# A change to a kernel

A Trainium2 kernel in raw Bass. Each change is traced through the code before it is run; then its result is given, and at the end why.

## The inputs

The reference program's inputs, by name, type and shape:

~~~text
x: float32 [3125, 128]
src: int32 [50000]
dst: int32 [50000]
L0_gnn_gate_w: float32 [256, 1]
L0_gnn_gate_b: float32 [1]
L1_gnn_Wl: float32 [2, 128, 512]
L1_gnn_bl: float32 [2, 512]
L1_gnn_Wr: float32 [2, 128, 512]
L1_gnn_br: float32 [2, 512]
L1_gnn_att: float32 [2, 4, 128]
L1_gnn_bias: float32 [2, 128]
L1_gnn_ln_g: float32 [2, 128]
L1_gnn_ln_b: float32 [2, 128]
L3_gnn_W_self1: float32 [128, 128]
L3_gnn_W_neigh1: float32 [128, 128]
L3_gnn_b1: float32 [128]
L3_gnn_W_self2: float32 [128, 128]
L3_gnn_W_neigh2: float32 [128, 128]
L3_gnn_b2: float32 [128]
~~~

## The kernel

This version passes the check below. Parts that the changes do not touch are left out, as marked.

~~~python
from contextlib import ExitStack, contextmanager
import concourse.bass as bass
from concourse import mybir
F32 = mybir.dt.float32
BF16 = mybir.dt.bfloat16
U16 = mybir.dt.uint16
I32 = mybir.dt.int32
ALU = mybir.AluOpType
ACT = mybir.ActivationFunctionType
P = 128
N = 3125
E = 50000
C = 128
H = 4
LAYERS = 2
NODE_TILES = -(-N // P)
NODES_FULL = N // P
NODES_REST = N - NODES_FULL * P
EDGE_TILES = -(-E // P)
EDGES_FULL = E // P
EDGES_REST = E - EDGES_FULL * P
EDGE_BLOCKS = -(-EDGE_TILES // P)
SLOT_BLOCKS = 4
GROUP = 8
WIDE = 16
HALF = GROUP // 2
SLOTS = -(-(EDGE_TILES + NODE_TILES - 1) // (2 * WIDE)) * 2 * WIDE
SB = SLOTS // SLOT_BLOCKS
ITERS = SLOTS // GROUP
# ... lines 30 to 35 stand in the diff
ACC_BANKS = -(-(SIDE + NODE_TILES * (H + 1)) // BANK)
W_SHIFT = 3
W_NODES = 1 << W_SHIFT
WINDOWS = -(-N // W_NODES)
W_COLS = NODE_TILES * W_NODES
SPARE = 4
WSLOTS = -(-(EDGE_TILES + WINDOWS) // 16) * 16
NEG = -1e30
LN_EPS = 1e-5
SLOPE = 0.2
L0_EPS = 0.1
assert SLOTS % SLOT_BLOCKS == 0 and SB <= P and ACC_BANKS < BANKS and SLOTS >= EDGE_TILES + NODE_TILES - 1
# ... lines 48 to 50 left out
def fresh(nc, name):
    return f"{name}_{nc.next_id()}"
def linker(engine, sem):
    count = [0]
    def link(ins):
        count[0] += 1
        ins.then_inc(sem, 1)
        engine.wait_ge(sem, count[0])
    return link
@contextmanager
def phase(nc, **counts):
    s, every = {}, []
    for name, n in counts.items():
        handles = [nc.alloc_semaphore(name=fresh(nc, name)) for _ in range(n or 1)]
        every += handles
        s[name] = handles if n else handles[0]
    with nc.Block() as block:
        yield block, s
    nc.clear_and_free_semaphores(every)
    nc.all_engine_barrier()
def make_slots(nc, c, src, dst, rel_rows, dst_line):
    with ExitStack() as ctx:
        def sb(name, shape, dt=F32):
            return ctx.enter_context(nc.sbuf_tensor(fresh(nc, name), shape, dt))
# ... lines 75 to 84 left out
        first = sb("first", [P, EDGE_BLOCKS])
# ... lines 86 to 102 left out
        ps = ctx.enter_context(nc.psum_tensor(fresh(nc, "slot_ps"), [P, BANKS * BANK], F32))
        PRE, SRC, DST, TIL, USE, REL, ROW, BRK = (k * BANK for k in range(BANKS))
        with phase(nc, pads=0, loads=0, iotas=0, vec=0, pe=0, row_parts=0, rows_out=0, rows_back=0) as (block, s):
            @block.gpsimd
            def _(pool):
                link = linker(pool, s["iotas"])
                link(nc.gpsimd.iota(slot_no[:, :], [[1, SLOTS]], base=0, channel_multiplier=0,
                                    allow_small_or_imprecise_dtypes=True))
                link(nc.gpsimd.iota(tile_id[:, :], [[P, EDGE_BLOCKS]], base=0, channel_multiplier=1,
                                    allow_small_or_imprecise_dtypes=True))
                link(nc.gpsimd.memset(outside[:, :], -5.0))
# ... lines 114 to 236 left out
def norm_relu(nc, c, x, out, gain=None, shift=None, dot=None):
    ACT_TILES = 10
    with ExitStack() as ctx:
# ... lines 240 to 244 left out
        if dot is not None:
            prod = ctx.enter_context(nc.sbuf_tensor(fresh(nc, "prod"), [P, C], F32))
        with phase(nc, stats=0, var=0, std=0, scaled=0, shifted=0, rows=0, vec=0) as (block, s):
            @block.vector
            def _(dve):
# ... lines 250 to 276 left out
                nc.vector.tensor_scalar(mine, mine, 0.0, None, ALU.max).then_inc(s["rows"], 1)
                if dot is not None:
                    dve.wait_ge(s["rows"], 1 + ACT_TILES)
                    for k in range(2):
                        for t in range(NODE_TILES):
                            link(nc.vector.scalar_tensor_tensor(
                                out=prod[:, :], in0=out[:, t, :], scalar=1.0, in1=dot[0][:, k * C:(k + 1) * C],
                                op0=ALU.mult, op1=ALU.mult,
                                accum_out=dot[2][:, t:t + 1] if k else dot[1][:, t, C:C + 1]))
            @block.scalar
            def _(act):
                act.wait_ge(s["vec"], 1)
                nc.scalar.activation(std[:, :], std[:, :], ACT.Sqrt).then_inc(s["std"], 1)
                if gain is not None:
                    for t in range(0, NODE_TILES, 5):
                        act.wait_ge(s["shifted"], t + 5)
                        nc.scalar.activation(out[:, t:t + 5, :], out[:, t:t + 5, :], ACT.Relu)
                    return
                act.wait_ge(s["vec"], 3)
                for t in range(ACT_TILES):
                    nc.scalar.activation(out[:, t, :], x[:, t, :], ACT.Relu, bias=bias[:, t:t + 1],
                                         scale=rstd[:, t:t + 1]).then_inc(s["rows"], 1)
def first_indices(nc, c, idx_ready, group):
    n = group // 2
    for half in range(2):
        nc.vector.tensor_copy(c.idx_now[:, half * n:(half + 1) * n],
                              c.idx[:, half * n:(half + 1) * n]).then_inc(idx_ready[half], 1)
def gather_rows(nc, c, pool, rows, table, s, filled=None):
    group = rows.shape[1]
    n = group // 2
    with pool.Fori(0, SLOTS // group) as i:
        for u in range(group):
            half = u // n
# ... lines 310 to 312 left out
            elif filled is not None:
                pool.wait_ge(filled, group * i + u + 1 + HALF)
            if filled is not None or u % n == 0:
                pool.sem_inc(s["let_go"], 1)
            nc.gpsimd.indirect_dma_start(
                out=rows[:, u, :], out_offset=None, in_=table,
                in_offset=bass.IndirectOffsetOnAxis(ap=c.idx_now[:, u:u + 1], axis=0),
                compute_op=ALU.bypass if filled is None else ALU.add).then_inc(s["gathered"][u], 16)
def next_indices(nc, c, copy, i, half, idx_ready, group):
    n = group // 2
    copy(c.idx_now[:, half * n:(half + 1) * n],
         c.idx[:, bass.ds((i + 1) * group + half * n, n)]).then_inc(idx_ready[half], 1)
# ... lines 325 to 330 left out
        last = nc.tensor.matmul(acc[:, b * BANK:(b + 1) * BANK], c.zeros[:, 0:P], c.zeros[:, :], start=True, stop=True)
    return last
def spread_rows(sp, rel_rows, spread, s, group):
    n = group // 2
    def load(first_slot, half):
        sp.dma_start(spread[:, half, :], bass.AP(rel_rows.tensor, (first_slot + half * n) * P,
                                                 [[0, P], [1, n * P]])).then_inc(s["spread"][half], 16)
    for half in range(2):
        load(0, half)
    with sp.Fori(0, SLOTS // group) as i:
        for half in range(2):
            sp.wait_ge(s["hot_t"], 2 * i + 1 + half)
            load((i + 1) * group, half)
    for half in range(2):
        sp.wait_ge(s["spread"][half], 16 * (SLOTS // group + 1))
def gat_weights(nc, c, g, layer, Wl, Wr, bl, br, att, bias, ln_g, ln_b):
    with nc.sbuf_tensor(fresh(nc, "prod_w"), [P, C], F32) as prod, nc.sbuf_tensor(fresh(nc, "bl_all"), [P, HC], F32) as bl_all:
        with phase(nc, loads=0, vec=0) as (block, s):
            @block.sync
            def _(sp):
                sp.dma_start(g.w[0][:, 0:HC], Wl[layer, :, :]).then_inc(s["loads"], 16)
                sp.dma_start(g.w[1][:, 0:HC], Wr[layer, :, :]).then_inc(s["loads"], 16)
                sp.dma_start(g.att[:, :], rows_of(att, layer * HC, HC)).then_inc(s["loads"], 16)
                sp.dma_start(bl_all[:, :], rows_of(bl, layer * HC, HC)).then_inc(s["loads"], 16)
                sp.dma_start(g.b_sum[:, 0:HC], rows_of(br, layer * HC, HC)).then_inc(s["loads"], 16)
                sp.dma_start(g.b_out[:, :], rows_of(bias, layer * C, C)).then_inc(s["loads"], 16)
                sp.dma_start(g.gain[:, :], rows_of(ln_g, layer * C, C)).then_inc(s["loads"], 16)
                sp.dma_start(g.shift[:, :], rows_of(ln_b, layer * C, C)).then_inc(s["loads"], 16)
            @block.vector
            def _(dve):
                link = linker(dve, s["vec"])
                dve.wait_ge(s["loads"], 8 * 16)
                link(nc.vector.tensor_tensor(out=g.b_sum[:, 0:HC], in0=g.b_sum[:, 0:HC], in1=bl_all[:, :], op=ALU.add))
                for m in (g.w[0], g.w[1], g.b_sum):
                    for h in range(H):
                        link(nc.vector.scalar_tensor_tensor(
                            out=prod[:, :], in0=m[:, h * C:(h + 1) * C], scalar=SLOPE, in1=g.att[:, h * C:(h + 1) * C],
                            op0=ALU.mult, op1=ALU.mult, accum_out=m[:, HC + h:HC + h + 1]))
                for h in range(H):
                    link(nc.vector.scalar_tensor_tensor(out=g.b_out[:, :], in0=bl_all[:, h * C:(h + 1) * C],
                                                        scalar=1.0 / H, in1=g.b_out[:, :], op0=ALU.mult, op1=ALU.add))
def gat_tables(nc, c, g, h, xl_table):
    U = 5
# ... lines 374 to 382 stand in the diff
                    nc.tensor.transpose(ps[:, TURNED, t % 2, 0:P], h[:, t, :], c.ident[:, :]).then_inc(s["turned"], 1)
                turn(0)
                for t in range(NODE_TILES):
                    if t + 1 < NODE_TILES:
                        turn(t + 1)
                    pe.wait_ge(s["h_t"], t + 1)
                    if t >= 2:
                        pe.wait_ge(s["xl"], t - 1)
                        pe.wait_ge(s["xr"], t - 1)
                    nc.tensor.matmul(ps[:, LEFT, t % 2, :], h_t[:, t % 2, :], g.w[0][:, 0:HC], start=True, stop=True)
                    nc.tensor.matmul(ps[:, RIGHT, t % 2, :], h_t[:, t % 2, :], g.w[1][:, 0:HC], start=True, stop=True)
                    for k in range(2):
                        last = nc.tensor.matmul(ps[:, LINEAR, t % 2, k * H:(k + 1) * H], h_t[:, t % 2, :],
                                                g.w[k][:, HC:XLW], start=True, stop=True)
                    last.then_inc(s["proj"], 1)
            @block.scalar
            def _(act):
                def take_turned(t):
                    act.wait_ge(s["turned"], t + 1)
# ... lines 402 to 454 stand in the diff
                                              in1=g.att[:, h * C:(h + 1) * C], op0=ALU.max, op1=ALU.mult,
                                              accum_out=part[:, h:h + 1])
    return last
# ... lines 458 to 472 stand in the diff
            @block.tensor
            def _(pe):
                with pe.Fori(0, ITERS) as i:
                    tiles = load_tiles(nc, c, i, GROUP)
# ... lines 477 to 535 stand in the diff
        return ap.rearrange("r (b h e) -> r b h e", b=SLOT_BLOCKS, h=H)
    def over_heads(brk):
        return brk.unsqueeze(2).to_broadcast([SB, SLOT_BLOCKS, H, P])
    er, es, run, more, brk_f, brk_b = (part(k) for k in range(6))
    with ExitStack() as ctx:
        carry = ctx.enter_context(nc.sbuf_tensor(fresh(nc, "carry"), [SB, SLOT_BLOCKS * H], F32))
        ends = ctx.enter_context(nc.sbuf_tensor(fresh(nc, "ends"), [SB, SLOT_BLOCKS * H], F32))
        over = ctx.enter_context(nc.sbuf_tensor(fresh(nc, "over"), [H, SLOTS + 2], F32))
        slot_keep = ctx.enter_context(nc.sbuf_tensor(fresh(nc, "slot_keep"), [H, SLOTS], F32))
        ps = ctx.enter_context(nc.psum_tensor(fresh(nc, "soft_ps"), [P, BANKS * BANK], F32))
        with phase(nc, masked=0, turned=0, rows=0, ends=0, slots=0, over=0, carried=0, pick=0, ex=0, vec=0, breaks=0,
                   alpha=0, back=0) as (block, s):
            @block.tensor
            def _(pe):
                for n, e in enumerate((c.e, c.e_self)):
                    if n == 0:
                        pe.wait_ge(s["masked"], 1)
                    for b in range(SLOT_BLOCKS):
                        for h in range(H):
                            at = n * ROWS + (b * H + h) * P
                            last = nc.tensor.transpose(ps[0:SB, at:at + P], e[:, b * SB:(b + 1) * SB, h], c.ident[:, :])
                    last.then_inc(s["turned"], 1)
                pe.wait_ge(s["rows"], 2)
# ... lines 559 to 571 left out
                for h in range(H):
                    for b in range(SLOT_BLOCKS):
                        at = (2 + h) * BANK + b * SB
# ... lines 575 to 578 left out
            def _(act):
                nc.scalar.copy(split(brk_f), over_heads(c.brk_before[:, :, :])).then_inc(s["breaks"], 1)
                nc.scalar.copy(split(brk_b), over_heads(c.brk_after[:, :, :])).then_inc(s["breaks"], 1)
                for n, to in enumerate((er, es)):
                    act.wait_ge(s["turned"], n + 1)
                    nc.scalar.copy(to, ps[0:SB, n * ROWS:(n + 1) * ROWS]).then_inc(s["rows"], 1)
# ... lines 585 to 591 left out
            def _(dve):
# ... lines 593 to 626 left out
                dve.wait_ge(s["rows"], 2)
# ... lines 628 to 630 left out
                nc.vector.tensor_tensor(out=er, in0=er, in1=run, op=ALU.subtract).then_inc(s["pick"], 1)
                nc.vector.tensor_tensor(out=es, in0=es, in1=run, op=ALU.subtract).then_inc(s["pick"], 1)
# ... lines 633 to 635 left out
                scan(2, er, brk_f, None, False, total=True)
                scan(3, run, brk_b, c.open_to_end[:, :, :], True)
                link(nc.vector.tensor_tensor(out=run, in0=run, in1=es, op=ALU.add))
                link(nc.vector.reciprocal(run, run))
                nc.vector.tensor_tensor(out=es, in0=er, in1=run, op=ALU.mult)\
                  .then_inc(s["alpha"], 1)
def gat_messages(nc, c, g, xl_table, h, inv_deg):
    HOTS = 4
    with ExitStack() as ctx:
        hot = ctx.enter_context(nc.sbuf_tensor(fresh(nc, "hot_a"), [P, HOTS, H, P], F32))
        plain = ctx.enter_context(nc.sbuf_tensor(fresh(nc, "plain"), [P, 2, HALF, P], F32))
# ... lines 647 to 653 stand in the diff
            @block.scalar
            def _(act):
                with act.Fori(0, ITERS) as i:
                    for half in range(2):
                        for u in range(half * HALF, (half + 1) * HALF):
                            act.wait_ge(s["gathered"][u], 16 * i + 16)
                        next_indices(nc, c, nc.scalar.copy, i, half, s["idx_ready"], GROUP)
            @block.vector
            def _(dve):
                first_indices(nc, c, s["idx_ready"], GROUP)
                dve.sem_inc(s["used"], GROUP)
                dve.sem_inc(s["hot"], GROUP)
                nc.vector.memset(c.e[:, :, H:H + 1], 1.0)
                with dve.Fori(0, ITERS) as i:
                    for u in range(GROUP):
                        half, r = u // HALF, u % HALF
                        if r == 0:
                            dve.wait_ge(s["used"], GROUP * i + u + HALF)
                            dve.wait_ge(s["hot"], GROUP * i + u + HALF)
                            nc.vector.tensor_tensor(
                                out=plain[:, half, :, :], in0=c.iota[:, :].unsqueeze(1).to_broadcast([P, HALF, P]),
                                in1=c.rel[:, bass.ds(i * GROUP + u, HALF)].unsqueeze(2).to_broadcast([P, HALF, P]),
                                op=ALU.is_equal).then_inc(s["plain"], 1)
                            dve.wait_ge(s["plain"], 2 * i + half + 1)
                        dve.wait_ge(s["used"], GROUP * i + u + 1 + GROUP - HOTS)
                        nc.vector.tensor_tensor(
# ... lines 680 to 682 left out
                            .to_broadcast([P, H, P]), op=ALU.mult).then_inc(s["hot"], 1)
            @block.tensor
            def _(pe):
                clear_sums(nc, c, acc).then_inc(s["cleared"], 1)
                pe.wait_ge(s["cleared"], 1)
                with pe.Fori(0, ITERS) as i:
                    tiles = load_tiles(nc, c, i, GROUP)
                    for u in range(GROUP):
                        pe.wait_ge(s["hot"], GROUP * i + u + 1 + GROUP)
                        pe.wait_ge(s["gathered"][u], 16 * i + 16)
# ... lines 693 to 696 left out
                        nc.tensor.matmul(acc[:, bass.ds(tiles[u] * (H + 1) + SIDE, H + 1)], plain[:, u // HALF, u % HALF, :],
                                         c.e[:, bass.ds(i * GROUP + u, 1), :].rearrange("p a h -> p (a h)"),
                                         start=False, stop=False, skip_group_check=True).then_inc(s["used"], 1)
        with phase(nc, vec=0, mixed=0) as (block, s):
            @block.vector
            def _(dve):
                link = linker(dve, s["vec"])
                side = acc[:, SIDE:SIDE + NODE_TILES * (H + 1)].rearrange("p (t k) -> p t k", k=H + 1)
# ... lines 705 to 722 left out
def window_slots(nc, c, src, dst, lo, key, bank, place):
    HALF_W = WSLOTS // 2
    with ExitStack() as ctx:
        def sb(name, shape, dt=F32):
            return ctx.enter_context(nc.sbuf_tensor(fresh(nc, name), shape, dt))
# ... lines 728 to 740 left out
        first = sb("w_first", [P, EDGE_BLOCKS])
# ... lines 742 to 752 left out
        ps = ctx.enter_context(nc.psum_tensor(fresh(nc, "win_ps"), [P, 4, 2, BANK], F32))
        LO, HI, DST, WIN = range(4)
        with phase(nc, pads=0, loads=0, iotas=0, vec=0, pe=0) as (block, s):
            @block.gpsimd
            def _(pool):
                link = linker(pool, s["iotas"])
                link(nc.gpsimd.iota(slot_no[:, :], [[1, WSLOTS]], base=0, channel_multiplier=0,
                                    allow_small_or_imprecise_dtypes=True))
                link(nc.gpsimd.iota(tile_id[:, :], [[P, EDGE_BLOCKS]], base=0, channel_multiplier=1,
                                    allow_small_or_imprecise_dtypes=True))
# ... lines 763 to 849 left out
            def _(act):
                act.wait_ge(s["pe"], 2)
                nc.scalar.copy(lo[:, :].rearrange("p (k s) -> p k s", k=2), ps[:, LO, :, 0:HALF_W])
# ... lines 853 to 868 left out
def count_edges(nc, c, lo, key, bank, place, counts):
    G = 16
    HOTS = 8
    QUAD = 4
    LEAD = BANKS - 2
    with ExitStack() as ctx:
# ... lines 875 to 877 left out
        ps = ctx.enter_context(nc.psum_tensor(fresh(nc, "count_ps"), [P, BANKS * BANK], F32))
# ... lines 879 to 882 left out
        with phase(nc, numbers=0, cleared=0, hot=0, added=0, taken=0) as (block, s):
            @block.gpsimd
            def _(pool):
                nc.gpsimd.iota(numbers[:, :], [[1, W_COLS]], base=0, channel_multiplier=0,
                               allow_small_or_imprecise_dtypes=True).then_inc(s["numbers"], 1)
# ... lines 888 to 890 left out
                dve.sem_inc(s["added"], HOTS)
# ... lines 892 to 901 left out
            def _(pe):
# ... lines 903 to 907 left out
                with pe.Fori(0, WSLOTS // G) as i:
                    now = load(bank, 0, i, mybir.EngineType.PE, (BANKS - 1) * BANK)
# ... lines 910 to 921 left out
            def _(act):
                act.sem_inc(s["taken"], LEAD)
                flat = counts[:, :, :].rearrange("p w c -> p (w c)")
                with act.Fori(0, WSLOTS // G) as i:
                    before = load(bank, BANKS - 1, i, mybir.EngineType.Activation, (BANKS - 1) * BANK)
                    to = load(place, 0, i, mybir.EngineType.Activation, (WINDOWS + SPARE) * W_COLS)
# ... lines 928 to 936 left out
def gate_row(nc, c, h_wide, node_gate, gate_b, gate_src, v_line):
    with nc.sbuf_tensor(fresh(nc, "v_rows"), [NODE_TILES, P], F32) as v_rows, \
            nc.psum_tensor(fresh(nc, "v_ps"), [NODE_TILES, P], F32) as ps:
        with phase(nc, turned=0, copied=0, stored=0) as (block, s):
            @block.tensor
            def _(pe):
                nc.tensor.transpose(ps[:, :], node_gate[:, :], c.ident[:, :]).then_inc(s["turned"], 1)
            @block.vector
            def _(dve):
                nc.vector.tensor_scalar(gate_src[:, :], h_wide[:, :, C], gate_b, None, ALU.add)
                dve.wait_ge(s["turned"], 1)
                nc.vector.tensor_copy(v_rows[:, :], ps[:, :]).then_inc(s["copied"], 1)
            @block.sync
            def _(sp):
                sp.wait_ge(s["copied"], 1)
                sp.dma_start(v_line.rearrange("(t p) -> t p", p=P), v_rows[:, :]).then_inc(s["stored"], 16)
                sp.wait_ge(s["stored"], 16)
def gated_layer(nc, c, counts, counts_line, work, inv, gate_src, v_line, x, h):
    chunks = chunks_of_windows()
    T = BANK // P
    BUFS = 4
    FIRST = 8
    with ExitStack() as ctx:
        wgt = ctx.enter_context(nc.sbuf_tensor(fresh(nc, "wgt"), [P, BUFS, BANK], F32))
        total_v = ctx.enter_context(nc.sbuf_tensor(fresh(nc, "total_v"), [P, BANK], F32))
        v_all, total, sum_t = (work[:, k, :, :] for k in range(3))
        ps = ctx.enter_context(nc.psum_tensor(fresh(nc, "gated_ps"), [P, 3, 2, BANK], F32))
# ... lines 964 to 978 left out
        with phase(nc, v=2, saved=0, tanh=0, exp=0, wgt=0, used=0, added=0, added_v=0, sum_t=0, prod=0, res=0, vec=0)\
                as (block, s):
            @block.sync
            def _(sp):
                for q, (low, size) in enumerate(chunks):
                    if q >= 2:
                        sp.wait_ge(s["tanh"], step(q - 1, 0))
                    sp.dma_start(v_all[:, q % 2, 0:size * W_NODES], rows_of(v_line, low * W_NODES, size * W_NODES))\
                      .then_inc(s["v"][q % 2], 16)
                    sp.dma_start(counts_line[:, low:low + size, :], counts[:, 1 + low:1 + low + size, :])\
                      .then_inc(s["saved"], 16)
                sp.wait_ge(s["saved"], 16 * len(chunks))
# ... lines 991 to 1020 left out
                        nc.gpsimd.tensor_copy(to, wgt[:, n % BUFS, 0:width(n)]).then_inc(s["added"], 1)
# ... lines 1022 to 1052 left out
            def _(dve):
# ... lines 1054 to 1062 left out
                def result(q):
                    tiles = tiles_of(q)
                    own = inv[:, tiles[0]:tiles[-1] + 1]
# ... lines 1066 to 1075 left out
                for q, (low, size) in enumerate(chunks):
                    for k in range(NODE_TILES):
# ... lines 1078 to 1083 left out
                        if by_vector(n):
                            to = total_v[:, 0:width(n)]
# ... lines 1086 to 1101 left out
def dense_layer(nc, c, counts, work, h, inv_deg, x, sage=None, table=None, counts_line=None):
    chunks = chunks_of_windows()
    T = BANK // P
    BUFS = 4
    with ExitStack() as ctx:
        cnt = ctx.enter_context(nc.sbuf_tensor(fresh(nc, "cnt"), [P, BUFS, BANK], F32))
        sum_t, h_t, res = (work[:, k, :, :] for k in range(3))
        ps = ctx.enter_context(nc.psum_tensor(fresh(nc, "dense_ps"), [P, 4, 2, BANK], F32))
# ... lines 1110 to 1114 left out
        with phase(nc, cast_a=0, cast_d=0, used=0, summed=0, sum_t=0, turned=0, h_t=0, prod=0, vec=0, res=0,
                   stored=2, restored=len(chunks)) as (block, s):
# ... lines 1117 to 1126 left out
            def _(pe):
# ... lines 1128 to 1134 left out
                def finish(q):
# ... lines 1136 to 1140 left out
                    for t in tiles_of(q):
                        at = slice(t % T * P, (t % T + 1) * P)
# ... lines 1143 to 1187 left out
            def _(dve):
                link = linker(dve, s["vec"])
                def result(q):
                    tiles = tiles_of(q)
# ... lines 1192 to 1212 left out
                    else:
                        to = x[:, tiles[0]:tiles[-1] + 1, :]
# ... lines 1215 to 1223 left out
            def _(sp):
# ... lines 1225 to 1228 left out
                if table is not None:
                    for q in range(len(chunks)):
                        tiles = tiles_of(q)
# ... lines 1232 to 1237 left out
def graph_layers(nc, x_in, src, dst, gate_w, gate_b, Wl, bl, Wr, br, att, bias, ln_g, ln_b,
# ... lines 1239 to 1246 left out
    with ExitStack() as ctx, ExitStack() as early:
        def sb(name, shape, dt=F32, within=ctx):
            return within.enter_context(nc.sbuf_tensor(fresh(nc, name), shape, dt))
# ... lines 1250 to 1255 left out
        class c:
            iota = sb("iota", [P, P])
            part = sb("part", [P, 1])
            ident = sb("ident", [P, P])
            ones = sb("ones", [P, P])
            zeros = sb("zeros", [P, BANK], BF16)
        with phase(nc, clear=0, loads=0) as (block, s):
            @block.vector
            def _(dve):
                nc.vector.memset(x[:, :, :], 0.0).then_inc(s["clear"], 1)
            @block.sync
            def _(sp):
                sp.wait_ge(s["clear"], 1)
                sp.dma_start(x[:, 0:NODES_FULL, :], x_in[0:NODES_FULL * P, :].rearrange("(t p) c -> p t c", p=P))\
                  .then_inc(s["loads"], 16)
                sp.dma_start(x[0:NODES_REST, NODES_FULL, :], x_in[NODES_FULL * P:N, :]).then_inc(s["loads"], 16)
                for ap, to in zip((W_self1, W_neigh1, W_self2, W_neigh2), weights):
                    sp.dma_start(to[:, :], ap).then_inc(s["loads"], 16)
                for ap, to in zip((b1, b2), biases):
                    sp.dma_start(to[:, :], rows_of(ap, 0, C)).then_inc(s["loads"], 16)
                sp.wait_ge(s["loads"], 8 * 16)
        with phase(nc, iotas=0) as (block, s):
            @block.gpsimd
            def _(pool):
                link = linker(pool, s["iotas"])
                link(nc.gpsimd.iota(c.iota[:, :], [[1, P]], base=0, channel_multiplier=0,
                                    allow_small_or_imprecise_dtypes=True))
                link(nc.gpsimd.iota(c.part[:, :], [[1, 1]], base=0, channel_multiplier=1,
                                    allow_small_or_imprecise_dtypes=True))
            @block.vector
            def _(dve):
                nc.vector.memset(c.ones[:, :], 1.0)
                nc.vector.memset(c.zeros[:, :], 0.0)
                dve.wait_ge(s["iotas"], 2)
                nc.vector.tensor_scalar(c.ident[:, :], c.iota[:, :], c.part[:, 0:1], None, ALU.is_equal)
        assert E < 1 << 16
        with ExitStack() as part:
# ... lines 1293 to 1295 left out
            flat = tables[:, :, :].rearrange("p k s -> p (k s)")
# ... lines 1297 to 1302 left out
            with ExitStack() as inner:
# ... lines 1304 to 1306 left out
                with phase(nc, loads=0) as (block, s):
                    @block.sync
                    def _(sp):
                        sp.dma_start(gate_w_all[:, :], rows_of(gate_w, 0, 2 * C)).then_inc(s["loads"], 16)
                        sp.dma_start(gate_b_all[:, :], rows_of(gate_b, 0, 1)).then_inc(s["loads"], 16)
                        sp.wait_ge(s["loads"], 32)
# ... lines 1313 to 1315 left out
        c.rel = sb("rel", [P, SLOTS], within=early)
        c.idx = sb("idx", [P, SLOTS + WIDE], I32, within=early)
        c.idx_now = sb("idx_now", [P, WIDE], I32, within=early)
        c.slot_tile = sb("slot_tile", [1, SLOTS], I32, within=early)
        c.valid = sb("valid", [P, SLOTS], within=early)
        c.invalid_neg = sb("invalid_neg", [P, SLOTS], within=early)
        c.brk_before = sb("brk_before", [SB, SLOT_BLOCKS, P], within=early)
        c.brk_after = sb("brk_after", [SB, SLOT_BLOCKS, P], within=early)
        c.open_from_start = sb("open_from_start", [SB, SLOT_BLOCKS, P], within=early)
        c.open_to_end = sb("open_to_end", [SB, SLOT_BLOCKS, P], within=early)
        c.slot_brk = sb("slot_brk", [H, 2, SLOTS], within=early)
        make_slots(nc, c, src, dst, rel_rows, dst_line)
        norm_relu(nc, c, x, h)
        with ExitStack() as part:
            c.rows = sb("rows", [P, GROUP, XRW], within=part)
# ... lines 1331 to 1338 stand in the diff
                b_out = sb("b_out", [P, C], within=part)
                gain = sb("gain", [P, C], within=part)
                shift = sb("shift_ln", [P, C], within=part)
            for layer in range(LAYERS):
# ... lines 1343 to 1349 stand in the diff
            @block.vector
            def _(dve):
                nc.vector.tensor_tensor(out=x[:, :, :], in0=x[:, :, :], in1=h[:, :, :], op=ALU.add)
        early.close()
        work = sb("work", [P, 3, 2, BANK])
        counts = sb("counts", [P, 1 + WINDOWS, W_COLS], U16)
        norm_relu(nc, c, x, h)
        dense_layer(nc, c, counts, work, h, inv_deg, x, counts_line=counts_line)
        norm_relu(nc, c, x, h)
        for k in range(2):
            dense_layer(nc, c, counts, work, h, inv_deg, x,
                        sage=(weights[2 * k][:, :], weights[2 * k + 1][:, :], biases[k][:, :]),
                        table=h_table if k == 0 else None)
            with phase(nc, moved=0) as (block, s):
                @block.sync
                def _(sp):
                    if k == 0:
                        sp.dma_start(h[:, :, :], h_table.rearrange("(t p) c -> p t c", p=P)).then_inc(s["moved"], 16)
                        sp.wait_ge(s["moved"], 16)
                    else:
                        sp.dma_start(out[0:NODES_FULL * P, :].rearrange("(t p) c -> p t c", p=P),
                                     x[:, 0:NODES_FULL, :]).then_inc(s["moved"], 16)
                        sp.dma_start(out[NODES_FULL * P:N, :], x[0:NODES_REST, NODES_FULL, :])\
                          .then_inc(s["moved"], 16)
                        sp.wait_ge(s["moved"], 32)
# ... lines 1375 to 1391 left out
~~~

## The check

Each version is built for the chip and then run in the instruction-level simulator with its race detector on. The run must end, and the outputs must be finite and agree with the reference within bounds. A version can fail by a data race, a semaphore race, a deadlock, NaN or inf, wrong values, a read of memory that it has not written, or a refusal by the build. The simulator fills memory that was never written with NaN and refuses most reads of bytes that still belong to an earlier tile.

## Change 1, to the kernel above

~~~diff
--- before.py
+++ after.py
@@ -30,6 +30,10 @@
 HC = H * C
 XLW = HC + H
 XRW = HC + 2 * H
+XRH = XRW // 2
+HALF_C = HC // 2
+PARTS = 3
+RING = 4
 SIDE = NODE_TILES * C
 BANK = 512
 BANKS = 8
@@ -374,9 +378,20 @@
     with ExitStack() as ctx:
         h_t = ctx.enter_context(nc.sbuf_tensor(fresh(nc, "h_t"), [P, 2, P], F32))
         part = ctx.enter_context(nc.sbuf_tensor(fresh(nc, "self_part"), [P, NODE_TILES, H], F32))
+        own = ctx.enter_context(nc.sbuf_tensor(fresh(nc, "self_e"), [P, NODE_TILES, H], F32))
+        lin_r = ctx.enter_context(nc.sbuf_tensor(fresh(nc, "lin_r"), [P, NODE_TILES, H], F32))
+        lin_l = ctx.enter_context(nc.sbuf_tensor(fresh(nc, "lin_l"), [P, NODE_TILES, H], F32))
+        xl = ctx.enter_context(nc.sbuf_tensor(fresh(nc, "xl_ring"), [P, RING, XLW], F32))
+        xr = ctx.enter_context(nc.sbuf_tensor(fresh(nc, "xr_ring"), [P, RING, XRW], F32))
+        left = ctx.enter_context(nc.sbuf_tensor(fresh(nc, "left_over"), [P, RING, XRW], F32))
         ps = ctx.enter_context(nc.psum_tensor(fresh(nc, "tab_ps"), [P, 4, 2, BANK], F32))
         TURNED, LEFT, RIGHT, LINEAR = range(4)
-        with phase(nc, turned=0, h_t=0, proj=0, xl=0, xr=0, lin=0, z=0, parts=0, z_used=0, stored=0) as (block, s):
+        def in_halves(ap):
+            return ap.rearrange("p (k w) -> p k w", k=2)
+        def right_halves(t):
+            return in_halves(xr[:, t % RING, :])[:, :, 0:HALF_C]
+        with phase(nc, turned=0, h_t=0, proj=0, xl=0, xr=0, lin=0, z=0, parts=0, z_used=0, stored=RING, gap=0,
+                   first=0, left=0, second=0, third=0) as (block, s):
             @block.tensor
             def _(pe):
                 def turn(t):
@@ -402,53 +417,92 @@
                     if t >= 2:
                         act.wait_ge(s["proj"], t - 1)
                     nc.scalar.copy(h_t[:, t % 2, :], ps[:, TURNED, t % 2, 0:P]).then_inc(s["h_t"], 1)
+                def second_part(t):
+                    act.wait_ge(s["left"], t + 1)
+                    nc.scalar.copy(g.xr3[:, t, 1, :], left[:, t % RING, :]).then_inc(s["second"], 1)
+                LAG = 2
                 take_turned(0)
                 for t in range(NODE_TILES):
                     if t + 1 < NODE_TILES:
                         take_turned(t + 1)
                     act.wait_ge(s["proj"], t + 1)
-                    nc.scalar.copy(g.xl[:, t, 0:HC], ps[:, LEFT, t % 2, :]).then_inc(s["xl"], 1)
+                    if t >= RING:
+                        act.wait_ge(s["stored"][t % RING], 16 * (t // RING))
+                        act.wait_ge(s["z"], t - RING + 1)
+                    nc.scalar.copy(xl[:, t % RING, 0:HC], ps[:, LEFT, t % 2, :]).then_inc(s["xl"], 1)
+                    act.wait_ge(s["xr"], t + 1)
+                    nc.scalar.copy(g.xr3[:, t, 0, :], xr[:, t % RING, :]).then_inc(s["first"], 1)
+                    if t >= LAG:
+                        second_part(t - LAG)
+                for t in range(NODE_TILES - LAG, NODE_TILES):
+                    second_part(t)
             @block.gpsimd
             def _(pool):
                 for t in range(NODE_TILES):
                     pool.wait_ge(s["xl"], t + 1)
                     pool.wait_ge(s["xr"], t + 1)
                     pool.wait_ge(s["z_used"], t + 1)
-                    nc.gpsimd.tensor_tensor(out=c.rows[:, t % U, 0:HC], in0=g.xl[:, t, 0:HC], in1=g.xr[:, t, 0:HC],
-                                            op=ALU.add).then_inc(s["z"], 1)
+                    nc.gpsimd.tensor_tensor(out=in_halves(c.rows[:, t % U, 0:HC]), in0=in_halves(xl[:, t % RING, 0:HC]),
+                                            in1=right_halves(t), op=ALU.add).then_inc(s["z"], 1)
+                    pool.wait_ge(s["first"], t + 1)
+                    if t >= RING:
+                        pool.wait_ge(s["second"], t - RING + 1)
+                        pool.wait_ge(s["third"], t - RING + 1)
+                    nc.gpsimd.tensor_tensor(out=left[:, t % RING, :], in0=xr[:, t % RING, :], in1=g.xr3[:, t, 0, :],
+                                            op=ALU.subtract).then_inc(s["left"], 1)
             @block.vector
             def _(dve):
                 def scores_of(t):
                     dve.wait_ge(s["z"], t + 1)
                     relu_scores(nc, g, c.rows[:, t % U, :], part[:, t, :]).then_inc(s["z_used"], 1)
+                def third_part(t):
+                    dve.wait_ge(s["second"], t + 1)
+                    nc.vector.tensor_tensor(out=g.xr3[:, t, 2, :], in0=left[:, t % RING, :], in1=g.xr3[:, t, 1, :],
+                                            op=ALU.subtract).then_inc(s["third"], 1)
                 dve.sem_inc(s["z_used"], U)
+                nc.vector.memset(xr[:, :, HALF_C:XRH], 0.0).then_inc(s["gap"], 1)
+                dve.wait_ge(s["gap"], 1)
                 LAG = 2
                 for t in range(NODE_TILES):
                     dve.wait_ge(s["proj"], t + 1)
-                    nc.vector.tensor_copy(g.xl[:, t, HC:XLW], ps[:, LINEAR, t % 2, 0:H]).then_inc(s["lin"], 1)
-                    nc.vector.tensor_tensor(out=g.xr[:, t, HC:XLW], in0=ps[:, LINEAR, t % 2, H:2 * H],
+                    if t >= RING:
+                        dve.wait_ge(s["stored"][t % RING], 16 * (t // RING))
+                        dve.wait_ge(s["left"], t - RING + 1)
+                    nc.vector.tensor_copy(xl[:, t % RING, HC:XLW], ps[:, LINEAR, t % 2, 0:H]).then_inc(s["lin"], 1)
+                    nc.vector.tensor_copy(lin_l[:, t, :], ps[:, LINEAR, t % 2, 0:H])
+                    nc.vector.tensor_tensor(out=lin_r[:, t, :], in0=ps[:, LINEAR, t % 2, H:2 * H],
                                             in1=g.b_sum[:, HC:XLW], op=ALU.add)
-                    nc.vector.tensor_tensor(out=g.xr[:, t, 0:HC], in0=ps[:, RIGHT, t % 2, :],
-                                            in1=g.b_sum[:, 0:HC], op=ALU.add).then_inc(s["xr"], 1)
+                    nc.vector.tensor_tensor(out=xr[:, t % RING, XRW - H:XRW], in0=ps[:, LINEAR, t % 2, H:2 * H],
+                                            in1=g.b_sum[:, HC:XLW], op=ALU.add)
+                    nc.vector.tensor_tensor(out=right_halves(t), in0=in_halves(ps[:, RIGHT, t % 2, :]),
+                                            in1=in_halves(g.b_sum[:, 0:HC]), op=ALU.add).then_inc(s["xr"], 1)
                     if t >= LAG:
                         scores_of(t - LAG)
+                        third_part(t - LAG)
                 for t in range(NODE_TILES - LAG, NODE_TILES):
                     scores_of(t)
-                own = g.xr[:, :, XLW:XRW]
+                    third_part(t)
+                link = linker(dve, s["parts"])
                 dve.wait_ge(s["z_used"], U + NODE_TILES)
                 dve.wait_ge(s["xr"], NODE_TILES)
-                nc.vector.tensor_tensor(out=own, in0=g.xl[:, :, HC:XLW], in1=g.xr[:, :, HC:XLW], op=ALU.add)\
-                  .then_inc(s["parts"], 1)
-                dve.wait_ge(s["parts"], 1)
-                nc.vector.scalar_tensor_tensor(out=own, in0=part[:, :, :], scalar=1.0 - SLOPE, in1=own,
-                                               op0=ALU.mult, op1=ALU.add)
+                dve.wait_ge(s["lin"], NODE_TILES)
+                dve.wait_ge(s["third"], NODE_TILES)
+                link(nc.vector.tensor_tensor(out=own[:, :, :], in0=lin_l[:, :, :], in1=lin_r[:, :, :], op=ALU.add))
+                link(nc.vector.scalar_tensor_tensor(out=own[:, :, :], in0=part[:, :, :], scalar=1.0 - SLOPE,
+                                                    in1=own[:, :, :], op0=ALU.mult, op1=ALU.add))
+                for k in range(PARTS):
+                    to = g.xr3[:, :, k, HALF_C:XRH]
+                    link(nc.vector.tensor_copy(to, own[:, :, :]))
+                    if k + 1 < PARTS:
+                        link(nc.vector.tensor_tensor(out=own[:, :, :], in0=own[:, :, :], in1=to, op=ALU.subtract))
             @block.sync
             def _(sp):
                 for t in range(NODE_TILES):
                     sp.wait_ge(s["xl"], t + 1)
                     sp.wait_ge(s["lin"], t + 1)
-                    sp.dma_start(xl_table[t * P:(t + 1) * P, :], g.xl[:, t, :]).then_inc(s["stored"], 16)
-                sp.wait_ge(s["stored"], 16 * NODE_TILES)
+                    sp.dma_start(xl_table[t * P:(t + 1) * P, :], xl[:, t % RING, :]).then_inc(s["stored"][t % RING], 16)
+                for r in range(RING):
+                    sp.wait_ge(s["stored"][r], 16 * len(range(r, NODE_TILES, RING)))
 def relu_scores(nc, g, z, part):
     for h in range(H):
         last = nc.vector.scalar_tensor_tensor(out=z[:, h * C:(h + 1) * C], in0=z[:, h * C:(h + 1) * C], scalar=0.0,
@@ -458,15 +512,27 @@
 def gat_scores(nc, c, g, rel_rows, xl_table):
     PSB = 4
     with ExitStack() as ctx:
-        hot_t = ctx.enter_context(nc.sbuf_tensor(fresh(nc, "hot_ta"), [P, 2, HALF * P], F32))
+        hot_t = ctx.enter_context(nc.sbuf_tensor(fresh(nc, "hot_ta"), [P, 2, HALF * P], BF16))
         spread = ctx.enter_context(nc.sbuf_tensor(fresh(nc, "spread_a"), [P, 2, HALF * P], BF16))
         part = ctx.enter_context(nc.sbuf_tensor(fresh(nc, "edge_part"), [P, GROUP, H], F32))
+        side = ctx.enter_context(nc.sbuf_tensor(fresh(nc, "side"), [P, GROUP, 2, H], F32))
         ps = ctx.enter_context(nc.psum_tensor(fresh(nc, "xr_ps"), [P, PSB, 2, BANK], F32))
         assert PSB == HALF
-        with phase(nc, used=0, let_go=0, gathered=GROUP, spread=2, hot_t=0, xr=0, placed=0, parts=0) as (block, s):
+        rows = c.rows[:, :, 0:XLW]
+        with phase(nc, idx_ready=0, used=0, let_go=0, gathered=GROUP, spread=2, hot_t=0, right=0, z=0, side=0, added=0,
+                   parts=0, scored=0) as (block, s):
             @block.gpsimd
             def _(pool):
-                gather_rows(nc, c, pool, c.rows[:, :, 0:XLW], xl_table, s, filled=s["placed"])
+                with pool.Fori(0, ITERS) as i:
+                    for u in range(GROUP):
+                        if u % 2 == 0:
+                            pool.wait_ge(s["idx_ready"], GROUP // 2 * i + u // 2 + 1)
+                        pool.wait_ge(s["used"], GROUP * i + u + 1)
+                        pool.sem_inc(s["let_go"], 1)
+                        nc.gpsimd.indirect_dma_start(
+                            out=rows[:, u, :], out_offset=None, in_=xl_table,
+                            in_offset=bass.IndirectOffsetOnAxis(ap=c.idx_now[:, u:u + 1], axis=0),
+                            compute_op=ALU.bypass).then_inc(s["gathered"][u], 16)
             @block.sync
             def _(sp):
                 spread_rows(sp, rel_rows, spread, s, GROUP)
@@ -477,59 +543,86 @@
                     for u in range(GROUP):
                         if u % HALF == 0:
                             pe.wait_ge(s["hot_t"], 2 * i + 1 + u // HALF)
-                        pe.wait_ge(s["placed"], GROUP * i + u + 1)
-                        left = hot_t[:, u // HALF, u % HALF * P:(u % HALF + 1) * P]
-                        xr = g.xr[:, bass.ds(tiles[u], 1), :].rearrange("p a c -> p (a c)")
+                        pe.wait_ge(s["used"], GROUP * i + u + 1 + GROUP - PSB)
+                        pe.wait_ge(s["side"], GROUP * i + u + 1 + GROUP - PSB)
+                        hot = hot_t[:, u // HALF, u % HALF * P:(u % HALF + 1) * P]
                         for k in range(2):
-                            last = nc.tensor.matmul(ps[:, u % PSB, k, 0:XRW // 2], left,
-                                                    xr[:, k * XRW // 2:(k + 1) * XRW // 2], start=True, stop=True)
-                        last.then_inc(s["xr"], 1)
+                            for n in range(PARTS):
+                                last = nc.tensor.matmul(
+                                    ps[:, u % PSB, k, 0:XRH], hot,
+                                    g.xr3[:, bass.ds(tiles[u], 1), n, k * XRH:(k + 1) * XRH]
+                                    .rearrange("p a c -> p (a c)"), start=n == 0, stop=k == 0 and n == PARTS - 1)
+                            if k == 0:
+                                last.then_inc(s["right"], 1)
+                        pe.wait_ge(s["gathered"][u], 16 * i + 16)
+                        nc.tensor.matmul(ps[:, u % PSB, 1, 0:XRH], c.ident[:, :], rows[:, u, HALF_C:XLW],
+                                         start=False, stop=True).then_inc(s["z"], 1)
             @block.scalar
             def _(act):
-                act.sem_inc(s["placed"], PSB)
+                act.sem_inc(s["side"], GROUP)
                 with act.Fori(0, ITERS) as i:
                     for u in range(GROUP):
-                        if u % 2 == 0:
-                            act.wait_ge(s["used"], GROUP * i + u + 2)
-                            nc.scalar.copy(c.idx_now[:, u:u + 2], c.idx[:, bass.ds(i * GROUP + u, 2)])
-                        act.wait_ge(s["xr"], GROUP * i + u + 1)
-                        nc.scalar.copy(c.e_self[:, bass.ds(i * GROUP + u, 1), :].rearrange("p a h -> p (a h)"),
-                                       ps[:, u % PSB, 1, XRW // 2 - H:XRW // 2])
-                        nc.scalar.copy(c.rows[:, u, :].rearrange("p (k w) -> p k w", k=2),
-                                       ps[:, u % PSB, :, 0:XRW // 2]).then_inc(s["placed"], 1)
+                        act.wait_ge(s["z"], GROUP * i + u + 1)
+                        if u % HALF == 0:
+                            act.wait_ge(s["scored"], 2 * i + u // HALF + 1)
+                        nc.scalar.copy(side[:, u, :, :], ps[:, u % PSB, :, HALF_C:XRH]).then_inc(s["side"], 1)
+                        if u % 2 == 1:
+                            nc.scalar.copy(c.idx_now[:, u - 1:u + 1], c.idx[:, bass.ds((i + 1) * GROUP + u - 1, 2)])\
+                              .then_inc(s["idx_ready"], 1)
+                        if u % HALF == HALF - 1:
+                            act.wait_ge(s["side"], GROUP * i + u + 1 + GROUP)
+                            nc.scalar.copy(c.e_self[:, bass.ds(i * GROUP + u + 1 - HALF, HALF), :],
+                                           side[:, u + 1 - HALF:u + 1, 0, :])
             @block.vector
             def _(dve):
                 def one_hot(spread_count, half, placed):
                     dve.wait_ge(s["spread"][half], spread_count)
                     if placed is not None:
-                        dve.wait_ge(s["xr"], placed)
+                        dve.wait_ge(s["z"], placed)
                     nc.vector.tensor_scalar(hot_t[:, half, :], spread[:, half, :], c.part[:, 0:1], None,
                                             ALU.is_equal).then_inc(s["hot_t"], 1)
+                for k in range(GROUP // 2):
+                    nc.vector.tensor_copy(c.idx_now[:, 2 * k:2 * k + 2], c.idx[:, 2 * k:2 * k + 2])\
+                      .then_inc(s["idx_ready"], 1)
                 dve.sem_inc(s["used"], GROUP)
+                dve.sem_inc(s["scored"], 2)
                 one_hot(16, 0, None)
                 one_hot(16, 1, None)
-                one_hot(32, 0, HALF)
+                def head(z, u, h):
+                    return nc.vector.scalar_tensor_tensor(
+                        out=rows[:, u, h * C:(h + 1) * C], in0=z, scalar=0.0, in1=g.att[:, h * C:(h + 1) * C],
+                        op0=ALU.max, op1=ALU.mult, accum_out=part[:, u, h:h + 1])
+                def combine(i, half):
+                    at = half * HALF
+                    dve.wait_ge(s["used"], GROUP * i + at + HALF + GROUP)
+                    dve.wait_ge(s["side"], GROUP * i + at + HALF + GROUP)
+                    nc.vector.scalar_tensor_tensor(
+                        out=c.e[:, bass.ds(i * GROUP + at, HALF), 0:H], in0=part[:, at:at + HALF, :],
+                        scalar=1.0 - SLOPE, in1=side[:, at:at + HALF, 1, :], op0=ALU.mult, op1=ALU.add)\
+                      .then_inc(s["scored"], 1)
                 def scores_of_group(i, last):
-                    def combine(u):
-                        dve.wait_ge(s["parts"], GROUP * i + u + 1)
-                        nc.vector.scalar_tensor_tensor(
-                            out=c.e[:, bass.ds(i * GROUP + u, 1), 0:H], in0=part[:, u:u + 1, :], scalar=1.0 - SLOPE,
-                            in1=c.rows[:, u:u + 1, HC:XLW], op0=ALU.mult, op1=ALU.add).then_inc(s["used"], 1)
                     for u in range(GROUP):
-                        dve.wait_ge(s["used"], GROUP * i + u + 1)
+                        dve.wait_ge(s["right"], GROUP * i + u + 1)
                         dve.wait_ge(s["gathered"][u], 16 * i + 16)
-                        relu_scores(nc, g, c.rows[:, u, :], part[:, u, :]).then_inc(s["parts"], 1)
-                        if u > 0:
-                            combine(u - 1)
-                        if u % HALF == HALF - 1 and not last:
-                            one_hot(16 * i + 32 + 16 * (u // HALF), 1 - u // HALF, GROUP * i + u // HALF * HALF + GROUP)
-                    combine(GROUP - 1)
+                        nc.vector.tensor_tensor(out=rows[:, u, 0:HALF_C], in0=ps[:, u % PSB, 0, 0:HALF_C],
+                                                in1=rows[:, u, 0:HALF_C], op=ALU.add).then_inc(s["added"], 1)
+                        if u % HALF == HALF - 1:
+                            if not last:
+                                one_hot(16 * i + 32, u // HALF, GROUP * i + u + 1)
+                        dve.wait_ge(s["z"], GROUP * i + u + 1)
+                        for h in range(2, H):
+                            head(ps[:, u % PSB, 1, (h - 2) * C:(h - 1) * C], u, h)
+                        dve.wait_ge(s["added"], GROUP * i + u + 1)
+                        head(rows[:, u, 0:C], u, 0)
+                        head(rows[:, u, C:2 * C], u, 1).then_inc(s["used"], 1)
+                        if u % HALF == HALF - 1:
+                            combine(i, u // HALF)
                 with dve.Fori(0, ITERS - 1) as i:
                     scores_of_group(i, False)
                 scores_of_group(ITERS - 1, True)
 def gat_softmax(nc, c, scratch):
     ROWS = SLOT_BLOCKS * H * P
-    flat = scratch.rearrange("p t c -> p (t c)")
+    flat = scratch.rearrange("p t n c -> p (t n c)").bitcast(F32)
     def part(k):
         return flat[0:SB, k * ROWS:(k + 1) * ROWS]
     def split(ap):
@@ -647,7 +740,11 @@
         share = ctx.enter_context(nc.sbuf_tensor(fresh(nc, "share"), [P, NODE_TILES * H], F32))
         acc = ctx.enter_context(nc.psum_tensor(fresh(nc, "acc1"), [P, BANKS * BANK], F32))
         assert HOTS == HALF
-        with phase(nc, idx_ready=2, used=0, let_go=0, gathered=GROUP, hot=0, plain=0, cleared=0) as (block, s):
+        with phase(nc, idx_ready=2, used=0, let_go=0, gathered=GROUP, hot=0, plain=0, cleared=0, own=0) as (block, s):
+            @block.sync
+            def _(sp):
+                sp.dma_start(g.xl, xl_table.rearrange("(t p) c -> p t c", p=P)).then_inc(s["own"], 16)
+                sp.wait_ge(s["own"], 16)
             @block.gpsimd
             def _(pool):
                 gather_rows(nc, c, pool, c.rows[:, :, 0:XLW], xl_table, s)
@@ -1331,8 +1428,9 @@
             c.e = sb("e", [P, SLOTS, H + 1], within=part)
             c.e_self = sb("e_self", [P, SLOTS, H], within=part)
             class g:
-                xl = sb("xl", [P, NODE_TILES, XLW], within=part)
-                xr = sb("xr", [P, NODE_TILES, XRW], within=part)
+                xr3 = sb("xr3", [P, NODE_TILES, PARTS, XRW], BF16, within=part)
+                xl = xr3[:, :, :, :].rearrange("p t n c -> p (t n c)").bitcast(F32)[:, 0:NODE_TILES * XLW]\
+                    .rearrange("p (t c) -> p t c", c=XLW)
                 w = [sb(f"w{k}", [P, XLW], within=part) for k in range(2)]
                 att = sb("att_all", [P, HC], within=part)
                 b_sum = sb("b_sum", [P, XLW], within=part)
@@ -1343,7 +1441,7 @@
                 gat_weights(nc, c, g, layer, Wl, Wr, bl, br, att, bias, ln_g, ln_b)
                 gat_tables(nc, c, g, h, xl_tables[layer])
                 gat_scores(nc, c, g, rel_rows, xl_tables[layer])
-                gat_softmax(nc, c, g.xr)
+                gat_softmax(nc, c, g.xr3)
                 gat_messages(nc, c, g, xl_tables[layer], h, inv_deg)
                 norm_relu(nc, c, h, h, gain=g.gain[:, :], shift=g.shift[:, :])
         with phase(nc, vec=0) as (block, s):
~~~

### Trace

1. Diff inventory.
- Constants: XRH=260, HALF_C=256, PARTS=3, RING=4.
- `gat_tables`: rings `xl`, `xr`, `left`, plus `own`, `lin_r`, `lin_l`; semaphores `stored` (4), `gap`, `first`, `left`, `second`, `third`. Right rows are split into three BF16 parts in `g.xr3`.
- `gat_scores`: BF16 `hot_t`, new `side`, plain gather, PE adds half of the gathered row, DVE reads PSUM; semaphores `idx_ready`, `right`, `z`, `side`, `added`, `scored`.
- `gat_softmax`: scratch is a bitcast view.
- `gat_messages`: SP reloads `g.xl`, semaphore `own`.
- `g`: `xr3` replaces `xl` and `xr`; `g.xl` is an alias of it.

2. Sizes. NODE_TILES=25, EDGE_TILES=391, SLOTS=416, ITERS=52, SB=104. `xr3` holds 25*3*520=39000 BF16, or 19500 fp32. `g.xl` needs 25*516=12900 and softmax needs 6*2048=12288, so both fit. Persistent bytes fall from 51600+52000 to 78000, a drop of 25600. The new `gat_tables` temporaries add 8256+8320+8320+1200=26096, for about 27.5 KB in that function. `gat_messages` had at least 8192+4096+400 beside the old 25600 bytes, so the old peak was higher and space closes.

3. Layout. Each `xr` row is two halves of 260: columns 0:256 data, 256:260 gap, 260:516 data, 516:520 linear term. `right_halves` writes [P,2,256], the memset fills 256:260, and `XRW - H:XRW` fills 516:520. Thus the copy of all 520 columns reads no unwritten byte; `xr` is incremented after all of these, and `gap` was awaited.

4. `xl` ring. At t=4, ACT and DVE wait `stored[0]` >= 16, tile 0's store. At t=24 the wait is 96, for tiles 0,4,...,20. Store t+4 cannot be issued before store t is consumed, so no two in-flight stores share a count. Pool's read of tile t-4 is closed for ACT by `z >= t-3`. Pool does not read the DVE-written tail. Final waits for r=0 are 16*7 and for the others 16*6, matching 25 tiles.

5. `xr` ring: may DVE overwrite while Pool or ACT still reads? At t=4 it waits `left >= 1`; Pool's `left` instruction waited `first >= 1`, covering ACT. The Pool `z` read of tile 0 is covered separately because `scores_of(0)` waited `z >= 1` at t=2. Pool order alone need not be trusted.

6. `left` ring and parts. Pool at t=4 waits `second >= 1` and `third >= 1`. Part 2 comes from ACT after `left`, and part 3 from DVE after `second`. Could they cycle? At t=2 DVE finishes `xr` 3 before `third_part(0)`; ACT finishes `first` 3, then `second_part(0)`, needing only `left` 1; Pool's tile 0 needs only the initial `z_used` and `first` 1. At t=24 the lags are the same and the tails drain tiles 23 and 24. No cycle is formed.

7. PSUM of `gat_tables`. LINEAR has three DVE reads, all before the `xr` increment; PE reuses parity t%2 after `xr >= t-1` and `xl >= t-1`. ACT reads LEFT and DVE reads RIGHT and LINEAR, in separate banks.

8. Final self scores. DVE waits `lin`, `xr`, `z_used` 30 and `third` 25. Each dependent operation is linked through `parts`. ACT's earlier writes into the gaps of parts 0 and 1 precede `third` through `first`, `left`, `second`. Three residual parts carry roughly fp32 precision, so the values stay near the old ones.

9. `gat_scores`, gather. Slot s waits `used >= s+1`; with the initial 8, s=8 needs slot 0 finished. The last slot 415 needs 416, so slot 407. Does `used` cover PE's read of `rows`? Its increment follows DVE's `z` wait, so yes. `idx_ready` starts with 4 DVE increments; group 1, u=0 needs 5, given by ACT at u=1 after `z` 2, hence after gathers 0 and 1. Could ACT's increment precede DVE's four? `z` needs `hot_t`, which DVE issues after them on a strict FIFO queue.

10. PE. `ps` is eight banks, two per slot. Slot 4 waits `used >= 9` and `side >= 9`, meaning DVE and ACT finished slot 0; slot 415 waits 420 on both, meaning slot 411 is finished. Bank k=0 gets three matmuls and stops; k=1 gets three with start only on n=0, then the identity matmul adds `rows[:, u, 256:516]`, 260 columns. The linear left term 512:516 lands on 256:260, correct. BF16 products pair BF16 with BF16 and the identity matmul pairs fp32 with fp32. DVE reads bank 0 after `right`, while PE writes bank 1: separate banks.

11. DVE. The add rewrites `rows` 0:256, disjoint from PE's operand. Heads 2 and 3 overwrite 256:512 only after `z`. The add is awaited through `added`. Each instruction has one PSUM tensor at most, legal. `combine` waits `used` and `side` 12 after slot 3, so `part` and `side` are complete.

12. `side` reuse: ACT at slot 8 waits `scored >= 3`, one combine past the initial 2, freeing half 0. Its `e_self` copy waits `side >= 12` after slot 3, its own four writes.

13. One-hot: at u=3, i=0 DVE needs `spread[0] >= 32` and `z >= 4`. SP loads after `hot_t >= 1`; PE slot 3 needs `used >= 8`, already present. Group 1 then awaits `hot_t` 3, the one just made. The last group makes none, so 104 increments match 104 halves and nothing hangs.

14. ACT against DVE in PSUM: after `z`, ACT reads `ps[:, u % PSB, :, HALF_C:XRH]` and DVE reads bank 1 at 0:256 of the same slot, with no ordering between them. The Trainium skill's PSUM page says even two reads in one bank and quadrant collide on the chip. Both are reads of settled data at disjoint columns, so no value depends on their order. The check may still count a bank conflict; the printed lines do not show whether read against read counts. This stays open.

15. Softmax and messages. Softmax runs after the score phase's barrier, so `xr3` is dead. SP then overwrites it with `g.xl` from the stored table, and waits 16; the consumers in the following phase stand behind the block's end. Gathers read the same DRAM table, read only. Remaining uses of `g.xl` are in left-out lines.

16. Weighing. Every write, ring reuse and count closes. The riskiest new access is DVE's PSUM read of bank 1: its data are closed by `dve.wait_ge(s["z"], GROUP * i + u + 1)` and its reuse by PE's `used` wait. The ACT/DVE read pair is the remaining danger, as a bank conflict. The forecast is a pass, with B as the alternative.

Verdict before the run: it passes the check (chance of passing: 72 in 100).

### Result

The version failed with a data race.

~~~text
PsumBankConflict: PSUM bank conflict (core 0): Activation READ(xr_ps_5814) and the earlier DVE READ(xr_ps_5814) both use PSUM bank 0, partitions 0-31, and nothing orders them: the earlier instruction is DVE instruction #2461 and engine Activation is only synchronized with DVE instructions through #2459.
Prior Instruction I-6511 : DVE TensorTensor wait:S[gathered_5818]>=R[DVE_tmp_6508] out=[dt.float32@rows_4534_set:[[4160, 128], [1, 256]]] in=[dt.float32@xr_ps_5814_set:[[4096, 128], [1, 256]], dt.float32@rows_4534_set:[[4160, 128], [1, 256]]] op=AluOpType.add  update:S[added_5832]++1
Current Instruction I-6400 : ACT TensorCopy wait:S[scored_5834]>=R[Activation_tmp_6397] out=[dt.float32@side_5813_set:[[64, 128], [1, 8]]] in=[dt.float32@xr_ps_5814_set+256:[[4096, 128], [512, 2], [1, 4]]]  update:S[side_5831]++1
~~~

## Trying a fix

Activation's copy into `side` reads columns 256:260 of both banks of slot 0. The earlier DVE TensorTensor is the add over `ps[:, u % PSB, 0, 0:HALF_C]` in bank 0. ACT waits on `z`, which PE raises after its identity matmul, and on `scored`, already 2 at slot 0. Neither follows the add, so ACT is synchronized with DVE only through #2459, while the add is #2461. Step 14 foresaw this kind of conflict but named only heads 2 and 3 in bank 1. The change's new `side` copy sets it off. This repair orders that copy after all three DVE reads of the slot; `used` is raised by head 1, after them. Waiting there covers both banks, while waiting on `added` would leave bank 1 open.

~~~diff
--- before.py
+++ after.py
@@ -564,4 +564,5 @@
                     for u in range(GROUP):
                         act.wait_ge(s["z"], GROUP * i + u + 1)
+                        act.wait_ge(s["used"], GROUP * i + u + 1 + GROUP)
                         if u % HALF == 0:
                             act.wait_ge(s["scored"], 2 * i + u // HALF + 1)
~~~

With the initial 8, `used` at GROUP * i + u + 9 means that DVE finished slot u, so both banks are free of DVE reads. DVE returns to them four slots later, through `right`, behind PE's wait on `side`. No cycle forms: `used` needs no `side` of its own slot, and `combine` waits for `side` only after raising `used`. The last wait is 424, which DVE reaches. The remaining risk is a second fault in later code, such as softmax's bitcast scratch or the values. Chance of passing: 85 in 100.

The patched version passed the check.

The run confirms that the patched version passes; it was not run on a chip. The patch cures the fault in both banks. The slot's `side` copy no longer overlaps its heads, though heads 0 and 1 read no PSUM and need not be ordered before it, and `combine` now stands behind copies that start after `used`. The `idx_now` refill moves later too. ACT's `z` wait is now redundant, since DVE waits for the same count before raising `used`.

## Why change 1 failed

The deciding rule is the one of the Trainium skill's PSUM page: ScalarE read against VectorE read in one bank and quadrant, disjoint columns included, is measured as `PSUM_COLLISION` with wrong data. A chip would be exposed to harm; the failing version was not run on one. Before the change ACT alone read `ps` in `gat_scores`, and DVE worked on `c.rows`, so no such pair existed.

The trace in hindsight. Step 14 went wrong in its judgement, and step 16 carried it into the forecast. Step 14 noticed that ACT and DVE read one slot "with no ordering between them" and cited the rule that two reads collide. It then assumed that "Both are reads of settled data at disjoint columns, so no value depends on their order". The same page says that colliding readers mostly get wrong data, at disjoint columns too. An unordered pair under that rule should have been weighed as a likely failure.

The step also named only bank 1, though the `:` in `ps[:, u % PSB, :, HALF_C:XRH]` takes k = 0 as well. Step 16 did name the read pair as the remaining danger, yet forecast a pass; the `z` wait it offered orders DVE after PE and says nothing about ACT. Step 7 also miscounted: the printed loop has four DVE reads of LINEAR per tile, not three, though all four stand before the `xr` increment and its conclusion holds.

To carry over. When a change lets two engines access the same PSUM tile, list the banks each access pattern spans and require that the two accesses be ordered, directly or through a third engine, wherever they share a bank and quadrant. This holds even for two reads of disjoint columns. A common wait on TensorE's result does not order the two readers.
